# A change to a kernel

A Trainium2 kernel in raw Bass. Each change is traced through the code before it is run; then its result is given, and at the end why.

## The inputs

From the reference program:

~~~python
kernel_name = 'mk_macaron_d1_jaxref_r8_c6a4de'
~~~

The reference program's inputs, by name, type and shape:

~~~text
L0_attn_x: float32 [8, 1024, 128]
L0_attn_Wq: float32 [128, 128]
L0_attn_Wk: float32 [128, 128]
L0_attn_Wv: float32 [128, 128]
L0_attn_Wo: float32 [128, 128]
L0_attn_bo: float32 [128]
L0_ffn_Wg: float32 [8, 128, 512]
L0_ffn_Wu: float32 [8, 128, 512]
L0_ffn_Wd: float32 [8, 512, 128]
~~~

## The kernel

This version passes the check below. Parts that the changes do not touch are left out, as marked.

~~~python
from collections import defaultdict
from contextlib import ExitStack
import concourse.bass as bass
from concourse import mybir
P = 128
F32 = mybir.dt.float32
F16 = mybir.dt.float16
BF16 = mybir.dt.bfloat16
I32 = mybir.dt.int32
ALU = mybir.AluOpType
ACT = mybir.ActivationFunctionType
AX = mybir.AxisListType
LN_EPS = 1e-5
ATT_EPS = 1e-5
HEADS = 16
W_EXP = 4
MIN_EXP = 40
H_EXP = 2 * (7 + W_EXP + 1) - 15
SQUARE_EXP = 20
F_EXP = 14
D_EXP = 8
F_H_EXP = 2 * (F_EXP + 4) - 15
EXP_MASK = 0x7F800000
LAG = 4
ATT_STEP = 102
NORM_LEAD = 15
OWED = {-3: 1, -2: 2, -1: 3, 0: 4, 1: 1, 2: -1, 3: -1, 4: -1, 5: -1}
QUIET = range(-4, 1)
TURNED = 8
SPARE = 680
ROWS_FROM = 20
def macaron_program(nc, x_d, wq_d, wk_d, wv_d, wo_d, bo_d, wg_d, wu_d, wd_d, out_d):
    B, L, E = x_d.shape
    X, _, FF = wg_d.shape
    D = E // HEADS
    T = 512
    TT = T // P
    BB = L // T
    NB = B * BB
    SL = FF // P
    NC = X * SL
    NP = 4
    CUTS = (0, SL, 2 * SL, 4 * SL, NC)
    NZ = len(CUTS) - 1
    assert E == P and BB == 2 and FF % P == 0 and L % T == 0 and X % NP == 0
    MAXIMA = [(1, "root_power", 3), (2, "root_unscale", 3), (2, "root_scale", 3), (3, "group_scales", 1), (3, "w_max", (0, 2)), (2, "w_max", (2, 1)), (7, "w_scale", 4), (8, "w_max", (1, 2)), (9, "w_max", (2, 2)),
# ... lines 47 to 49 left out
    WARM = (9, 1, 1)
    SPREADS = [(3, 3), (5, 4), (11, 5), (25, 6)]
    LATE = {("g", 1): 3, ("u", 1): 4, ("d", 1): 9, ("g", 2): 12, ("u", 2): 13, ("g", 3): 15, ("u", 3): 16, ("d", 2): 17}
    VECTOR_LOW = {(w, x): SL * x + (16 if x >= 4 else 8) + v for w, v in (("g", -5), ("u", -4), ("d", 1)) for x in range(4 - (w == "d"), X)}
# ... lines 54 to 58 left out
    NS = len(segs)
    NU = NS * NC
# ... lines 61 to 69 left out
    NE = len(parts)
    R0 = 2 * NZ - 2
    NF, N_ALL = seg_end[0], seg_end[1]
# ... lines 73 to 75 left out
    def room(t, n):
        share = {t: min(n, SPARE - load[t])}
        if share[t] < min(n, 192):
            return None
        while sum(share.values()) < n:
            t += 1
            share[t] = min(n - sum(share.values()), SPARE)
            if load[t] + share[t] > SPARE:
                return None
        return share
# ... lines 86 to 91 left out
        for u, part in share.items():
# ... lines 93 to 98 left out
    def gpsimd(t, kind, i, units):
        while any(t + k in pair for k in range(units)):
            t += 1
        pair.update({t + k: "pool" for k in range(units)})
        pool_at[t].append((kind, i))
        return t + units
    def take(t, kind, i, then=None):
        while t in held or t + 1 in held or (then and room(t + 1, T + 64) is None):
            t += 1
        held[t] = held[t + 1] = (kind, i)
        pe_at[t].append((kind, i))
        if then:
            vector(t + 1, then, i, T + 64)
        return t
    normed = {"": 0, "att_": 0}
    def layer_norm(t, i, of):
        t = vector(t, of + "stats", i, SPARE)
        t = vector(t, of + "aggr", i, SPARE // 2)
        pool_at[t].append((of + "rstd", i))
        t = max(t + 2, normed[of])
        for j in range(TT):
            act_at[t + j].append((of + "norm", TT * i + j))
        act_at[t + TT].append((of + "hi", i))
        t = gpsimd(t + TT + 1, of + "lo", i, 1)
        sp_at[t].append((of + "T", i))
        normed[of] = t
        return t + 1
    evacs = []
    def results(t, e):
        evacs.append((t - 1, "down", e))
        t = vector(t, "turn", e, T + 64)
        sp_at[t].append(("turn_out", e))
        pool_at[t + 3].append(("resid", e))
        return t + 6
    load.update({t: -(T + 64) for t in range(NF)})
    def first_use(x):
        return units.index((0, SL * x))
# ... lines 136 to 153 left out
    def blocks_of(b):
        return range(b * BB, (b + 1) * BB)
# ... lines 156 to 212 left out
        for half in range(2):
# ... lines 214 to 216 left out
        for half in range(2):
# ... lines 218 to 262 left out
    FIRST, LAST = -1, NU + LAG + 8
# ... lines 264 to 269 left out
    down_in, made = defaultdict(list), 0
# ... lines 271 to 282 left out
    with ExitStack() as ctx:
        def sb(name, shape, dt=F32):
            return ctx.enter_context(nc.sbuf_tensor(name, shape, dt))
        wg_hi, wg_lo = sb("wg_hi", [P, NC * P], F16), sb("wg_lo", [P, NC * P], F16)
        wu_hi, wu_lo = sb("wu_hi", [P, NC * P], F16), sb("wu_lo", [P, NC * P], F16)
        wd_hi, wd_lo = sb("wd_hi", [P, NC * P], F16), sb("wd_lo", [P, NC * P], F16)
        x_tok = sb("x_tok", [P, NB * TT, E])
        n_raw = NC * P
        NR = 3
# ... lines 292 to 294 left out
        raw_g, raw_u, raw_d = (arena[:, i * n_raw:(i + 1) * n_raw] for i in range(3))
        part, at = {}, 0
# ... lines 297 to 303 left out
        def ring(name, i):
            return part[name][:, i % NR * L:(i % NR + 1) * L]
        NHF = 4
        def h_sb(n):
            return arena[:, 3 * n_raw + n % NHF * T:3 * n_raw + (n % NHF + 1) * T]
        silu_sb = sb("silu_sb", [P, 3, T])
        NH = 8
# ... lines 311 to 313 left out
        NX = 2
        xn, xa = sb("xn", [P, NX, 2, T], F16), sb("xa", [P, BB, 2, T], F16)
        xn_hi, xn_lo, xa_hi, xa_lo = xn[:, :, 0, :], xn[:, :, 1, :], xa[:, :, 0, :], xa[:, :, 1, :]
        xn_tok = sb("xn_tok", [P, 2, T])
        half_tok = sb("half_tok", [P, 4, 2, T], F16)
        stats = sb("stats", [P, 4, TT, 6])
        mean_var = sb("mean_var", [P, 4, TT, 2])
        var_eps, rstd = sb("var_eps", [P, 4, TT]), sb("rstd", [P, 4, TT])
        shift = sb("shift", [P, 4, TT])
        minus_half = sb("minus_half", [P, TT])
        ident, ones = sb("ident", [P, P]), sb("ones", [P, P])
# ... lines 325 to 332 left out
        def col(i):
            return scal[:, i:i + 1]
        def cells(j, k, m=1):
            return scal[:, 16 * j + k:16 * j + k + m]
        amax_row, amax_all, pow2, scale, unscale = ([cells(j, k) for k in range(16)] for j in range(5))
        G, U, DN, Q, K, V, O = (0, 3, 6, 9), (1, 4, 7, 10), (2, 5, 8, 11), 12, 13, 14, 15
        def zone(x):
            return sum(SL * x >= cut for cut in CUTS[1:-1])
        h_first, h_scale, gu_unscale = ([col(80 + NZ * j + z) for z in range(NZ)] for j in range(3))
        out_scale, out_rec, att_eps = [col(92 + z) for z in range(NZ + 1)], col(97), col(98)
        out_unscale, bo_col = col(99), col(100)
        def group(n):
            return sum(units[n][1] >= cut for cut in CUTS[1:-1])
        raw_of = (raw_g, raw_u, raw_d)
        PIECES = [(0, 1), (1, 2), (2, 4), (4, 6), (6, 8)]
        def piece(w, i):
            a, b = PIECES[i]
            return raw_of[w][:, a * FF:b * FF]
        psum = [ctx.enter_context(nc.psum_tensor(f"bank{i}", [P, T], F32)) for i in range(8)]
        NG, NUP = 3, 3
        gate_ps, up_ps, down_ps, misc_ps = psum[0:3], psum[3:6], psum[6], psum[7]
        rep_d = nc.dram_tensor("rep_scratch", (B, 2, P, L), F32, kind="Internal").ap()
        term_d = nc.dram_tensor("term_scratch", (B, D, P, P), F32, kind="Internal").ap()
        turn_d = nc.dram_tensor("turn_scratch", (NE + NB, T, E), F32, kind="Internal").ap()
        rden_d = nc.dram_tensor("rden_scratch", (B, HEADS, L), F32, kind="Internal").ap()
        sems = {}
        def sem(name):
            if name not in sems:
                sems[name] = ctx.enter_context(nc.semaphore(name))
            return sems[name]
        x_rows = x_d.rearrange("b l e -> (b l) e")
        out_rows = out_d.rearrange("b l e -> (b l) e")
        def block_rows(rows, blk):
            return rows[blk * T:(blk + 1) * T, :].rearrange("(t p) e -> p t e", p=P)
        def x_block(blk):
            return x_tok[:, blk * TT:(blk + 1) * TT, :]
        def x_flat(blk):
            return x_block(blk).rearrange("p t e -> p (t e)")
        def cols(j, n=T):
            return slice(j * n, (j + 1) * n)
        def by_vector(w, x):
            return x == 0 or (w, x) in VECTOR_LOW
        def low_of(w, x):
            return sem(f"w{w}_lo" if by_vector(w, x) else f"w{w}_lo_pool")
        def low_count(w, x):
            return sum(by_vector(w, y) == by_vector(w, x) for y in range(x + 1))
        SPREAD = [(0, 1), (1, 1), (2, 1), (3, 2), (5, 1), (6, 3), (9, 3)]
        NROOT = 4
        def scaled_by(w, z):
            return "gud".index(w) + 1 if z == 0 else z + 3 + (w == "d" or z > 1)
        def top_half(j):
            return amax_row[j].bitcast(BF16)[:, 1:2].to_broadcast([P, P])
        def added(r):
            return 16 * (r // D * (D - 1) + r % D)
# ... lines 387 to 389 left out
            def load_x(blk):
                sp.dma_start(x_block(blk), block_rows(x_rows, blk)).then_inc(sem(f"x_in{blk}"), 16)
            def turn_out(kind, i, to):
                sp.wait_ge(sem("turn"), evac[kind, i])
                for k in range(P // Q32):
                    sp.dma_start(turn_d[to, :, cols(k, Q32)].rearrange("(s p) n -> p s n", p=Q32),
                                 turn_sb[cols(k, Q32), :].rearrange("p (s n) -> p s n", n=Q32)
                                 ).then_inc(sem("turn_out"), 16)
            load_x(0)
            def load_w(w, i):
                pair = slice(*PIECES[i])
                if w < 2:
                    sp.dma_start(piece(w, i).rearrange("p (x f) -> p x f", f=FF),
                                 (wg_d, wu_d)[w][pair, :, :].rearrange("x e f -> e x f")).then_inc(sem(f"w{w}_in{i}"), 16)
                else:
                    sp.dma_start(piece(w, i).rearrange("p (c e) -> p c e", e=E),
                                 wd_d[pair, :, :].rearrange("x (j p) e -> p (x j) e", p=P)).then_inc(sem(f"w{w}_in{i}"), 16)
# ... lines 407 to 491 left out
        def _(pe):
            def take_turn(kind, i):
                before = turn[kind, i] - 1
                if before >= 0:
                    was, k = turns[before]
                    pe.wait_ge(sem(consumer[was]), k + 1)
            def spread(i):
                k, m = SPREAD[i]
                if i < NROOT:
                    pe.wait_ge(sem("w_square"), k + m)
                elif i < NROOT + 2:
                    pe.wait_ge(sem("w_max"), 3 * (i - NROOT) + 1)
                else:
                    pe.wait_ge(sem("w_row"), 1)
                if i >= NROOT:
                    take_turn("spread", i)
                elif i:
                    pe.wait_ge(sem("root_power"), i)
                for j in range(m):
                    if i < NROOT:
                        made = pe.matmul(misc_ps[:, k + j:k + j + 1], ones_half[:, :], amax_row[k + j].bitcast(BF16)[:, 1:2], start=True, stop=True)
                        continue
                    made = pe.matmul(misc_ps[:, cols(j, P)], top_half(k + j), ident_half[:, :], start=True, stop=True)
                made.then_inc(sem("spread"), 1)
            def norm_T(s):
                if s:
                    pe.wait_ge(sem("lo_first"), 1)
                    pe.wait_ge(sem("norm_late"), 6)
                for t in range(TT):
                    if s == 0:
                        pe.wait_ge(sem(("norm", "norm_late")[t // 2]), t % 2 + 1)
                    made = pe.transpose(down_ps[:, cols(t, P)], xn_tok[:, 0, cols(t, P)], ident[:, :])
                made.then_inc(sem("norm_T"), 1)
            def firsts():
                pe.wait_ge(sem("xn_hi"), 1)
                for n in range(NG):
                    if n == 0:
                        pe.wait_ge(sem("wg_first"), 1)
                    elif n == NG - 1:
                        pe.wait_ge(sem("wg_hi"), 1)
                    pe.matmul(gate_ps[n][:, :], wg_hi[:, cols(n, P)], xn_hi[:, 0, :], start=True, stop=False)
                spread(1)
                pe.wait_ge(sem("wg_lo"), 1)
                for n in range(NG):
                    pe.matmul(gate_ps[n][:, :], wg_lo[:, cols(n, P)], xn_hi[:, 0, :], start=False, stop=False)
                spread(2)
                pe.wait_ge(sem("lo_first"), 1)
                for n in range(NG):
                    pe.matmul(gate_ps[n][:, :], wg_hi[:, cols(n, P)], xn_lo[:, 0, :], start=False, stop=True).then_inc(sem("gate"), 1)
                for n in range(NG):
                    if n == 0:
                        pe.wait_ge(sem("wu_first"), 1)
                    elif n == NG - 1:
                        pe.wait_ge(sem("wu_hi"), 1)
                    pe.matmul(up_ps[n][:, :], wu_hi[:, cols(n, P)], xn_hi[:, 0, :], start=True, stop=False)
                    pe.matmul(up_ps[n][:, :], wu_hi[:, cols(n, P)], xn_lo[:, 0, :], start=False, stop=False)
                norm_T(1)
                pe.wait_ge(sem("wu_lo"), 1)
                for n in range(NG):
                    pe.matmul(up_ps[n][:, :], wu_lo[:, cols(n, P)], xn_hi[:, 0, :], start=False, stop=True).then_inc(sem("up"), 1)
            def gate_high(n):
                s, c = units[n]
                i, bank = s % NX, gate_ps[n % NG]
                if c == 0:
                    pe.wait_ge(sem("lo_first"), 2) if s == 1 else pe.wait_ge(sem(f"xn_T{i}"), 16 * (s // NX))
                if s == 0 and c % SL == 0:
                    pe.wait_ge(sem("wg_hi"), c // SL + 1)
                if n >= NG:
                    pe.wait_ge(sem("silu"), n - NG + 1)
                pe.matmul(bank[:, :], wg_hi[:, cols(c, P)], xn_hi[:, i, :], start=True, stop=False)
                pe.matmul(bank[:, :], wg_hi[:, cols(c, P)], xn_lo[:, i, :], start=False, stop=False)
            def gate_low(n):
                s, c = units[n]
                if s == 0 and c % SL == 0:
                    pe.wait_ge(low_of("g", c // SL), low_count("g", c // SL))
                pe.matmul(gate_ps[n % NG][:, :], wg_lo[:, cols(c, P)], xn_hi[:, s % NX, :], start=False, stop=True
                          ).then_inc(sem("gate"), 1)
            def up(n):
                s, c = units[n]
                i, bank = s % NX, up_ps[n % NUP]
                if s == 0 and c % SL == 0:
                    pe.wait_ge(sem("wu_hi"), c // SL + 1)
                if n >= NF + NUP:
                    pe.wait_ge(sem("h_lo"), n - NUP - NF + 1)
                elif n >= NUP:
                    pe.wait_ge(sem("h"), n - NUP + 1)
                pe.matmul(bank[:, :], wu_hi[:, cols(c, P)], xn_hi[:, i, :], start=True, stop=False)
                pe.matmul(bank[:, :], wu_hi[:, cols(c, P)], xn_lo[:, i, :], start=False, stop=False)
                if s == 0 and c % SL == 0:
                    pe.wait_ge(low_of("u", c // SL), low_count("u", c // SL))
                pe.matmul(bank[:, :], wu_lo[:, cols(c, P)], xn_hi[:, i, :], start=False, stop=True).then_inc(sem("up"), 1)
            def down(n):
                s, c = units[n]
# ... lines 585 to 591 left out
                if s == 0 and c % SL == 0:
                    pe.wait_ge(sem("wd_hi"), c // SL + 1)
                if n == 0:
                    pe.wait_ge(sem("lo_first"), 2)
                if n and n in starts:
                    k = starts.index(n)
                    pe.wait_ge(sem("down_add"), k) if k <= 2 * NZ else pe.wait_ge(sem("down_evac"), k - 2 * NZ)
                first, last = n in starts, n + 1 in ends_at
                if n >= starts[-1]:
# ... lines 601 to 614 left out
                if s == 0 and c % SL == 0:
                    pe.wait_ge(low_of("d", c // SL), low_count("d", c // SL))
                pe.matmul(down_ps[:, :], wd_lo[:, cols(c, P)], h_hi[:, i, :], start=False, stop=last
                          ).then_inc(sem("down"), 1)
            def down_rows(n, half):
                c, i = units[n][1], n % NH
                first, last = n in starts, n + 1 in ends_at
                for t in (2 * half, 2 * half + 1):
                    out = (misc_ps, down_ps)[half][:, cols(t, P)]
                    pe.matmul(out, h_hi[:, i, cols(t, P)], wd_hi[:, cols(c, P)],
                              start=first and t % 2 == 0, stop=False)
                    pe.matmul(out, h_lo[:, i, cols(t, P)], wd_hi[:, cols(c, P)], start=False, stop=False)
                    made = pe.matmul(out, h_hi[:, i, cols(t, P)], wd_lo[:, cols(c, P)], start=False, stop=last and t % 2 == 1)
                return made
            def project(w, j):
                pe.matmul(misc_ps[:, :], watt_hi[w], xa_hi[:, j, :], start=True, stop=False)
                pe.matmul(misc_ps[:, :], watt_hi[w], xa_lo[:, j, :], start=False, stop=False)
                return pe.matmul(misc_ps[:, :], watt_lo[w], xa_hi[:, j, :], start=False, stop=True)
            def idle(k):
                for _ in range(k):
                    pe.matmul(gate_ps[0][:, 0:P], ones[:, :], ones[:, :], start=True, stop=True)
# ... lines 636 to 638 left out
            spread(0)
            idle(WARM[1])
            norm_T(0)
            idle(WARM[2])
            firsts()
            for n in range(FIRST, LAST):
                if NG <= n < NU:
# ... lines 646 to 683 left out
        def _(act):
            def norm(blk, t, k, out, of=0):
                act.activation(xn_tok[:, of, cols(t, P)], x_tok[:, blk * TT + t, :], ACT.Identity,
                               bias=shift[:, k, t:t + 1], scale=rstd[:, k, t:t + 1]).then_inc(sem(out), 1)
            def weight_high(w, hi, raw, of, x):
                z = zone(x)
                act.wait_ge(sem("w_scale"), scaled_by(w, z))
                act.activation(hi[:, cols(x, FF)], raw[:, cols(x, FF)], ACT.Copy, scale=scale[of[z]]
                               ).then_inc(sem(f"w{w}_hi"), 1)
                if not by_vector(w, x):
                    act.activation(raw[:, cols(x, FF)], raw[:, cols(x, FF)], ACT.Copy, scale=scale[of[z]]
                                   ).then_inc(sem(f"w{w}_scaled"), 1)
            def square(j):
                x, w = divmod(j, 3)
                act.wait_ge(sem(f"w{w}_in{x}"), 16)
                if j:
                    act.wait_ge(sem("w_square"), j)
                act.activation(down_sb[:, :], raw_of[w][:, cols(x, FF)], ACT.Square, scale=2.0 ** -SQUARE_EXP,
                               accum_out=amax_row[j]).then_inc(sem("w_square"), 1)
            def silu(n):
                act.wait_ge(sem("gate"), n + 1)
                if n >= 3:
                    act.wait_ge(sem("h"), n - 2)
                act.activation(silu_sb[:, n % 3, :], gate_ps[n % NG][:, :], ACT.Silu, scale=unscale[G[group(n)]]
                               ).then_inc(sem("silu"), 1)
            def high(n):
                act.wait_ge(sem("h"), n + 1)
                if n >= NH:
                    act.wait_ge(sem("down"), n - NH + 1)
                act.activation(h_hi[:, n % NH, :], up_ps[n % NUP][:, :] if n >= NF else h_sb(n), ACT.Copy).then_inc(sem("h_hi"), 1)
            def down_evac(e):
                act.wait_ge(sem("down"), ends_at[e])
                act.wait_ge(sem("turn"), evac["down", e] - 1)
                act.wait_ge(sem("out_scale"), NZ + 1)
                act.activation(down_sb[:, :], down_ps[:, :], ACT.Copy, scale=out_scale[NZ]).then_inc(sem("down_evac"), 1)
            act.wait_ge(sem("pool_half"), 1)
            act.activation(warm[:, :], minus_half[:, :], ACT.Silu)
            square(G[0])
            act.wait_ge(sem("shift"), 1)
            for t in range(2):
                norm(0, t, 0, "norm")
            act.wait_ge(sem("w_scale"), 1)
            j = cols(1, FF // 2)
            act.activation(wg_hi[:, j], raw_g[:, j], ACT.Copy, scale=scale[G[0]]).then_inc(sem("wg_hi"), 1)
            act.wait_ge(sem("norm_T"), 1)
            act.activation(xn_hi[:, 0, :], down_ps[:, :], ACT.Copy).then_inc(sem("xn_hi"), 1)
            square(U[0])
            square(DN[0])
            act.wait_ge(sem("w_scale"), 2)
            for half, made in ((0, "wu_first"), (1, "wu_hi")):
                j = cols(half, FF // 2)
                act.activation(wu_hi[:, j], raw_u[:, j], ACT.Copy, scale=scale[U[0]]).then_inc(sem(made), 1)
            weight_high("d", wd_hi, raw_d, DN, 0)
            silu(0)
            silu(1)
            square(G[1])
            act.wait_ge(sem("norm_T"), 2)
            act.activation(xn_hi[:, 1, :], down_ps[:, :], ACT.Copy).then_inc(sem("xn_hi"), 1)
            square(U[1])
            silu(2)
            for n in range(FIRST, LAST):
                if n - LAG in ends_at[2 * NZ:-1]:
                    down_evac(ends_at.index(n - LAG))
# ... lines 747 to 750 left out
                for kind, i in act_at[n]:
# ... lines 752 to 757 left out
                    elif kind == "norm":
                        k, t = divmod(i, TT)
                        if t == 0:
                            act.wait_ge(sem("shift"), k)
                            act.wait_ge(sem("lo"), k - 2) if k > 2 else act.wait_ge(sem("norm_T"), k)
                        norm(segs[k][1], t, k % 2, "norm")
                    elif kind == "hi":
                        act.wait_ge(sem("norm"), TT * (i - 1) + 2)
                        if i >= 4:
                            act.wait_ge(sem(f"xn_T{i % NX}"), 16 * ((i - 2) // NX))
                        act.activation(half_tok[:, i % 2, 0, :], xn_tok[:, 0, :], ACT.Copy).then_inc(sem("hi"), 1)
                    elif kind == "att_norm":
                        a, t = divmod(i, TT)
# ... lines 771 to 775 left out
                    elif kind == "att_hi":
                        act.wait_ge(sem("att_norm"), TT * (i + 1))
                        if i >= BB:
                            act.wait_ge(sem(f"xa_T{i % BB}"), 16 * (i // BB))
                        act.activation(half_tok[:, 2 + i % 2, 0, :], xn_tok[:, 1, :], ACT.Copy).then_inc(sem("att_hi"), 1)
                    elif kind == "k_evac":
                        b, j = divmod(i, BB)
# ... lines 783 to 787 left out
                        act.activation(ka[:, cols(j)], misc_ps[:, :], ACT.Copy, scale=unscale[K])
                        act.activation(kl[:, cols(j)], misc_ps[:, :], ACT.Relu, scale=unscale[K]).then_inc(sem("k_evac"), 1)
                    elif kind == "q_evac":
                        b, j = divmod(i, BB)
# ... lines 792 to 795 left out
                        act.activation(qa[:, cols(j)], misc_ps[:, :], ACT.Copy, scale=unscale[Q])
                        act.activation(ql[:, cols(j)], misc_ps[:, :], ACT.Relu, scale=unscale[Q]).then_inc(sem("q_evac"), 1)
                    elif kind == "v_evac":
                        b, j = divmod(i, BB)
                        act.wait_ge(sem("proj_v"), i + 1)
                        if b > 1:
                            act.wait_ge(sem("k_v"), BB * D * (b - 1))
                        act.activation(v_T[:, cols(b % 2 * BB + j)], misc_ps[:, :], ACT.Copy).then_inc(sem("v_evac"), 1)
                    elif kind == "out_hi":
                        act.wait_ge(sem("att_out"), BB * (i // BB + 1))
                        j = cols(i % BB)
                        act.activation(out_hi[:, j], num[:, j], ACT.Copy).then_inc(sem("out_hi"), 1)
                    elif kind == "wo_evac":
                        act.wait_ge(sem("wo"), i + 1)
# ... lines 810 to 828 left out
        def _(dve):
            def norm_stats(blk, k, out):
                for t in range(TT):
                    made = dve.bn_stats(stats[:, k, t, :], x_tok[:, blk * TT + t, :])
                made.then_inc(sem(out), 1)
            def norm_aggr(k, done, value, out):
                dve.wait_ge(sem(done), value)
                for t in range(TT):
                    made = dve.bn_aggr(mean_var[:, k, t, :], stats[:, k, t, :])
                made.then_inc(sem(out), 1)
            def piece_max(w, i, to):
                dve.wait_ge(sem(f"w{w}_in{i}"), 16)
                dve.tensor_reduce(to, piece(w, i), AX.X, ALU.max, apply_absolute_value=True).then_inc(sem("w_max"), 1)
            def norm_eps(blk, part, value):
                dve.wait_ge(sem("mean_lead"), value)
                dve.tensor_scalar(var_eps[:, blk, part], mean_var[:, blk, part, 1], LN_EPS, None, ALU.add).then_inc(sem("eps_lead"), 1)
            def norm_shift():
                dve.wait_ge(sem("rstd_lead"), 1)
                dve.scalar_tensor_tensor(shift[:, 0, 0:2], mean_var[:, 0, 0:2, 0], -1.0, rstd[:, 0, 0:2],
                                         ALU.mult, ALU.mult).then_inc(sem("shift"), 1)
            def norm_late(blk, t):
                dve.wait_ge(sem("rstd_lead"), 2 * blk + t // 2 + 1)
                if blk:
                    dve.wait_ge(sem("norm_T"), 1)
                dve.tensor_scalar(xn_tok[:, 0, cols(t, P)], x_tok[:, blk * TT + t, :], mean_var[:, blk, t, 0:1],
                                  rstd[:, blk, t:t + 1], ALU.subtract, ALU.mult).then_inc(sem("norm_late"), 1)
            def lead_stats(blk, t):
                return dve.bn_stats(stats[:, blk, t, :], x_tok[:, blk * TT + t, :])
            def lead_aggr(blk, t):
                return dve.bn_aggr(mean_var[:, blk, t, :], stats[:, blk, t, :])
            def row_maxima(i):
                k, m = SPREAD[i]
                dve.wait_ge(sem("w_max"), 10)
                dve.tensor_reduce(cells(0, k, m), amax_part[:, :, :], AX.X, ALU.max).then_inc(sem("w_row"), 1)
            def root_power(i):
                k, m = SPREAD[i]
                dve.wait_ge(sem("spread"), i + 1)
                for j in range(m):
                    made = dve.tensor_scalar(pow2[k + j].bitcast(I32), misc_ps[:, k + j:k + j + 1].bitcast(I32), 24, 23,
                                             ALU.logical_shift_right, ALU.logical_shift_left)
                made.then_inc(sem("root_power"), 1)
            def root_unscale(i):
                k, m = SPREAD[i]
                dve.wait_ge(sem("root_power"), i + 1)
                for j in range(k, k + m):
                    made = dve.tensor_scalar(unscale[j], pow2[j], 2.0 ** -124, 2.0 ** (64 + SQUARE_EXP - F_EXP), ALU.max, ALU.mult)
                made.then_inc(sem("root_unscale"), 1)
            def root_scale(i):
                k, m = SPREAD[i]
                dve.wait_ge(sem("root_unscale"), i + 1)
                dve.reciprocal(cells(3, k, m), cells(4, k, m)).then_inc(sem("w_scale"), 1)
# ... lines 880 to 895 left out
            def weight_scale(i):
                dve.wait_ge(sem("spread"), i + 1)
                take_scale(*SPREAD[i], "w_scale")
            def group_scales(z):
                dve.wait_ge(sem("w_scale"), scaled_by("u", z))
                exp = F_H_EXP if z < 2 else H_EXP
                dve.tensor_scalar(h_first[z], scale[G[z]], 2.0 ** -exp, None, ALU.mult)
                dve.tensor_scalar(gu_unscale[z], unscale[G[z]], unscale[U[z]], 0.5 * 2.0 ** exp, ALU.mult, ALU.mult
                                  ).then_inc(sem("h_first"), 1)
            def group_out(z):
                dve.wait_ge(sem("w_scale"), scaled_by("d", z))
                dve.wait_ge(sem("h_first"), z + 1)
                dve.tensor_scalar(out_scale[z], gu_unscale[z], unscale[DN[z]], None, ALU.mult).then_inc(sem("out_scale"), 1)
            def weight_low(w, hi, lo, raw, of, x):
                dve.wait_ge(sem(f"w{w}_hi"), x + 1)
                dve.scalar_tensor_tensor(lo[:, cols(x, FF)], raw[:, cols(x, FF)], scale[of[zone(x)]], hi[:, cols(x, FF)],
                                         ALU.mult, ALU.subtract).then_inc(low_of(w, x), 1)
            def h(n):
                dve.wait_ge(sem("silu"), n + 1)
                dve.wait_ge(sem("up"), n + 1)
                if n in starts[0:2 * NZ:2]:
                    dve.wait_ge(sem("h_first"), group(n) + 1)
                elif n == N_ALL:
                    dve.wait_ge(sem("h_scales"), 1)
                if NHF <= n < NF:
                    dve.wait_ge(sem("h_lo_first"), n - NHF + 1)
                dve.scalar_tensor_tensor(up_ps[n % NUP][:, :] if n >= NF else h_sb(n), silu_sb[:, n % 3, :],
                                         (h_scale if n >= N_ALL else h_first)[group(n)],
                                         up_ps[n % NUP][:, :],
                                         ALU.mult, ALU.mult).then_inc(sem("h"), 1)
            def low(n):
                dve.wait_ge(sem("h_hi"), n + 1)
                for j, made in ((slice(0, T), "h_lo"),) if n < NU - 1 else ((cols(0, T // 2), "h_lo_half"), (cols(1, T // 2), "h_lo")):
                    dve.tensor_tensor(h_lo[:, n % NH, j], up_ps[n % NUP][:, j], h_hi[:, n % NH, j], ALU.subtract
                                      ).then_inc(sem(made), 1)
            def down_add(e):
# ... lines 932 to 935 left out
                if z == 0:
                    dve.wait_ge(sem("wu_hi"), 1)
                    dve.tensor_scalar(total, down_ps[:, :], out_scale[z], None, ALU.mult).then_inc(sem("down_add"), 1)
                    return
                dve.wait_ge(sem("down_add"), e - 1)
# ... lines 941 to 944 left out
                dve.scalar_tensor_tensor(down_sb[:, :] if e >= R0 else total, down_ps[:, :], out_scale[z], total,
                                         ALU.mult, ALU.add).then_inc(sem("down_add"), 1)
            def turn_squares(kind, i):
                if evac[kind, i] > 1:
                    dve.wait_ge(sem("turn_out"), 16 * (P // Q32) * (evac[kind, i] - 1))
                dve.transpose(turn_sb[:, :], down_sb[:, :]).then_inc(sem("turn"), 1)
# ... lines 951 to 956 left out
            lead_aggr(0, 0)
            lead_aggr(0, 1).then_inc(sem("mean_lead"), 1)
            lead_stats(0, 3).then_inc(sem("stats"), 1)
            norm_eps(0, slice(0, 2), 1)
            dve.wait_ge(sem("stats"), 1)
            lead_aggr(0, 2)
            lead_aggr(0, 3).then_inc(sem("mean_lead"), 1)
            norm_eps(0, slice(2, 4), 2)
            norm_shift()
            root_power(0)
            dve.wait_ge(sem("x_in1"), 16)
            lead_stats(1, 0)
            root_unscale(0)
            lead_stats(1, 1).then_inc(sem("stats_lead"), 1)
            root_scale(0)
            norm_late(0, 2)
            norm_late(0, 3)
            dve.wait_ge(sem("stats_lead"), 2)
            lead_aggr(1, 0)
            lead_aggr(1, 1).then_inc(sem("mean_lead"), 1)
            j = cols(0, FF // 2)
            dve.wait_ge(sem("w_scale"), 1)
            dve.tensor_scalar(wg_hi[:, j], raw_g[:, j], scale[G[0]], None, ALU.mult).then_inc(sem("wg_first"), 1)
            norm_eps(1, slice(0, 2), 3)
            dve.wait_ge(sem("wg_first"), 1)
            weight_low("g", wg_hi, wg_lo, raw_g, G, 0)
            dve.wait_ge(sem("xn_hi"), 1)
            dve.tensor_tensor(xn_lo[:, 0, :], down_ps[:, :], xn_hi[:, 0, :], ALU.subtract).then_inc(sem("lo_first"), 1)
            lead_stats(1, 2)
            root_power(1)
            lead_stats(1, 3).then_inc(sem("stats"), 1)
            root_unscale(1)
            lead_aggr(1, 2)
            root_scale(1)
            dve.wait_ge(sem("stats"), 2)
            lead_aggr(1, 3).then_inc(sem("mean_lead"), 1)
            norm_late(1, 0)
            norm_eps(1, slice(2, 4), 4)
            norm_late(1, 1)
            root_power(2)
            group_scales(0)
            root_unscale(2)
            root_scale(2)
            group_out(0)
            norm_late(1, 2)
            norm_late(1, 3)
            weight_low("u", wu_hi, wu_lo, raw_u, U, 0)
            weight_low("d", wd_hi, wd_lo, raw_d, DN, 0)
            h(0)
            dve.wait_ge(sem("xn_hi"), 2)
            dve.tensor_tensor(xn_lo[:, 1, :], down_ps[:, :], xn_hi[:, 1, :], ALU.subtract).then_inc(sem("lo_first"), 1)
            h(1)
            for n in range(FIRST, LAST):
                if 2 <= n < NU:
# ... lines 1011 to 1015 left out
                for kind, i in dve_at[n]:
# ... lines 1017 to 1040 left out
                    elif kind == "h_scales":
                        dve.wait_ge(sem("out_scale"), NZ)
                        dve.tensor_reduce(out_scale[NZ], scal[:, 92:92 + NZ], AX.X, ALU.max).then_inc(sem("out_scale"), 1)
                        dve.wait_ge(sem("out_scale"), NZ + 1)
                        dve.reciprocal(out_rec, out_scale[NZ]).then_inc(sem("out_rec"), 1)
# ... lines 1046 to 1125 left out
                    elif kind == "watt_lo":
                        dve.wait_ge(sem("watt_hi"), i + 1)
                        dve.scalar_tensor_tensor(watt_half[:, 4 + i, :], watt_raw[i][:, :], scale[Q + i], watt_half[:, i, :],
                                                 ALU.mult, ALU.subtract).then_inc(sem("watt_lo"), 1)
        @block.gpsimd
        def _(pool):
            def row_scale(k, of, i):
                pool.wait_ge(sem(of + "mean_var"), i + 1 if of else i - 1)
                pool.tensor_scalar(var_eps[:, k, :], mean_var[:, k, :, 1], LN_EPS, None, ALU.add).then_inc(sem("pool_step"), 1)
                pool.tensor_scalar(shift[:, k, :], mean_var[:, k, :, 0], -1.0, None, ALU.mult)
                chain["step"] += 1
                pool.wait_ge(sem("pool_step"), chain["step"])
                pool.tensor_tensor(rstd[:, k, :], var_eps[:, k, :], minus_half[:, :], ALU.pow).then_inc(sem("pool_step"), 1)
                chain["step"] += 1
                pool.wait_ge(sem("pool_step"), chain["step"])
                pool.tensor_tensor(shift[:, k, :], shift[:, k, :], rstd[:, k, :], ALU.mult).then_inc(sem(of + "shift"), 1)
            chain = {"step": 0}
            def weight_low(w, hi, lo, raw, x):
                pool.wait_ge(sem(f"w{w}_scaled"), low_count(w, x))
                pool.tensor_tensor(lo[:, cols(x, FF)], raw[:, cols(x, FF)], hi[:, cols(x, FF)], ALU.subtract
                                   ).then_inc(low_of(w, x), 1)
            def low(n):
                pool.wait_ge(sem("h_hi"), n + 1)
                if n >= NH:
                    pool.wait_ge(sem("down"), n - NH + 1)
                pool.tensor_tensor(h_lo[:, n % NH, :], h_sb(n), h_hi[:, n % NH, :], ALU.subtract).then_inc(sem("h_lo_first"), 1)
            pool.memset(ident[:, :], 0.0).then_inc(sem("pool_zero"), 1)
            pool.memset(ident_half[:, :], 0.0).then_inc(sem("pool_zero"), 1)
            pool.memset(ones[:, :], 1.0)
# ... lines 1155 to 1163 left out
            for step, (k, part) in enumerate((k, cols(half, 2)) for k in range(2) for half in range(2)):
                pool.wait_ge(sem("eps_lead"), step + 1)
                pool.tensor_tensor(rstd[:, k, part], var_eps[:, k, part], minus_half[:, part], ALU.pow).then_inc(sem("rstd_lead"), 1)
            for n in range(FIRST, LAST):
                if 0 <= n - 1 < NF:
                    low(n - 1)
                for kind, i in pool_at[n]:
# ... lines 1171 to 1191 left out
                    elif kind == "att_lo":
                        pool.wait_ge(sem("att_hi"), i + 1)
                        pool.tensor_tensor(half_tok[:, 2 + i % 2, 1, :], xn_tok[:, 1, :], half_tok[:, 2 + i % 2, 0, :],
                                           ALU.subtract).then_inc(sem("att_lo"), 1)
                    elif kind == "att_resid":
                        pool.wait_ge(sem("turn_out"), 16 * (P // Q32) * evac["wo", i])
# ... lines 1198 to 1244 left out
_INS = ['L0_attn_x', 'L0_attn_Wq', 'L0_attn_Wk', 'L0_attn_Wv', 'L0_attn_Wo', 'L0_attn_bo',
        'L0_ffn_Wg', 'L0_ffn_Wu', 'L0_ffn_Wd']
def kernel(**inputs):
# ... lines 1248 to 1253 left out
    for name in _INS:
        a = _np.ascontiguousarray(inputs[name])
        arrays[f"in_{name}"] = a
        args.append(nc.dram_tensor(f"in_{name}", a.shape, _mybir.dt.from_np(a.dtype), kind="ExternalInput").ap())
    shape = inputs['L0_attn_x'].shape
    out = nc.dram_tensor("out_0", shape, _mybir.dt.float32, kind="ExternalOutput").ap()
# ... lines 1260 to 1263 left out
~~~

## The check

Each version is built for the chip and then run in the instruction-level simulator with its race detector on. The run must end, and the outputs must be finite and agree with the reference within bounds. A version can fail by a data race, a semaphore race, a deadlock, NaN or inf, wrong values, a read of memory that it has not written, or a refusal by the build. The simulator fills memory that was never written with NaN and refuses most reads of bytes that still belong to an earlier tile.

## Change 1, to the kernel above

~~~diff
--- before.py
+++ after.py
@@ -315,6 +315,7 @@
         xn, xa = sb("xn", [P, NX, 2, T], F16), sb("xa", [P, BB, 2, T], F16)
         xn_hi, xn_lo, xa_hi, xa_lo = xn[:, :, 0, :], xn[:, :, 1, :], xa[:, :, 0, :], xa[:, :, 1, :]
         xn_tok = sb("xn_tok", [P, 2, T])
+        x_T = xn_tok[:, 1, :]
         half_tok = sb("half_tok", [P, 4, 2, T], F16)
         stats = sb("stats", [P, 4, TT, 6])
         mean_var = sb("mean_var", [P, 4, TT, 2])
@@ -350,6 +351,7 @@
             return raw_of[w][:, a * FF:b * FF]
         psum = [ctx.enter_context(nc.psum_tensor(f"bank{i}", [P, T], F32)) for i in range(8)]
         NG, NUP = 3, 3
+        N32 = 3
         gate_ps, up_ps, down_ps, misc_ps = psum[0:3], psum[3:6], psum[6], psum[7]
         rep_d = nc.dram_tensor("rep_scratch", (B, 2, P, L), F32, kind="Internal").ap()
         term_d = nc.dram_tensor("term_scratch", (B, D, P, P), F32, kind="Internal").ap()
@@ -515,54 +517,61 @@
                 made.then_inc(sem("spread"), 1)
             def norm_T(s):
                 if s:
-                    pe.wait_ge(sem("lo_first"), 1)
-                    pe.wait_ge(sem("norm_late"), 6)
+                    pe.wait_ge(sem("x_T_first"), 1)
+                    pe.wait_ge(sem("norm_late"), 7)
                 for t in range(TT):
                     if s == 0:
-                        pe.wait_ge(sem(("norm", "norm_late")[t // 2]), t % 2 + 1)
-                    made = pe.transpose(down_ps[:, cols(t, P)], xn_tok[:, 0, cols(t, P)], ident[:, :])
+                        pe.wait_ge(sem("norm_late" if t else "norm"), max(t, 1))
+                    bank = up_ps[NUP - 1] if s == 0 and t >= TT // 2 else down_ps
+                    made = pe.transpose(bank[:, cols(t, P)], xn_tok[:, 0, cols(t, P)], ident[:, :])
+                    if s == 0 and t == TT // 2 - 1:
+                        made.then_inc(sem("norm_half"), 1)
                 made.then_inc(sem("norm_T"), 1)
+            def gate_raw(n, part, start, stop):
+                return pe.matmul(gate_ps[n % NG][:, part], raw_g[:, cols(n, P)], x_T[:, part], start=start, stop=stop)
             def firsts():
+                pe.wait_ge(sem("w0_in0"), 16)
+                pe.wait_ge(sem("x_T_first"), 1)
+                for n in range(NG):
+                    gate_raw(n, cols(0, T // 2), True, False)
+                spread(1)
+                pe.wait_ge(sem("x_T_second"), 1)
+                for n in range(NG):
+                    gate_raw(n, cols(1, T // 2), False, True).then_inc(sem("gate"), 1)
                 pe.wait_ge(sem("xn_hi"), 1)
-                for n in range(NG):
-                    if n == 0:
-                        pe.wait_ge(sem("wg_first"), 1)
-                    elif n == NG - 1:
-                        pe.wait_ge(sem("wg_hi"), 1)
-                    pe.matmul(gate_ps[n][:, :], wg_hi[:, cols(n, P)], xn_hi[:, 0, :], start=True, stop=False)
-                spread(1)
-                pe.wait_ge(sem("wg_lo"), 1)
-                for n in range(NG):
-                    pe.matmul(gate_ps[n][:, :], wg_lo[:, cols(n, P)], xn_hi[:, 0, :], start=False, stop=False)
-                spread(2)
-                pe.wait_ge(sem("lo_first"), 1)
-                for n in range(NG):
-                    pe.matmul(gate_ps[n][:, :], wg_hi[:, cols(n, P)], xn_lo[:, 0, :], start=False, stop=True).then_inc(sem("gate"), 1)
                 for n in range(NG):
                     if n == 0:
                         pe.wait_ge(sem("wu_first"), 1)
                     elif n == NG - 1:
                         pe.wait_ge(sem("wu_hi"), 1)
                     pe.matmul(up_ps[n][:, :], wu_hi[:, cols(n, P)], xn_hi[:, 0, :], start=True, stop=False)
+                spread(2)
+                pe.wait_ge(sem("lo_first"), 1)
+                for n in range(NG):
                     pe.matmul(up_ps[n][:, :], wu_hi[:, cols(n, P)], xn_lo[:, 0, :], start=False, stop=False)
-                norm_T(1)
                 pe.wait_ge(sem("wu_lo"), 1)
                 for n in range(NG):
                     pe.matmul(up_ps[n][:, :], wu_lo[:, cols(n, P)], xn_hi[:, 0, :], start=False, stop=True).then_inc(sem("up"), 1)
+                norm_T(1)
             def gate_high(n):
                 s, c = units[n]
                 i, bank = s % NX, gate_ps[n % NG]
                 if c == 0:
-                    pe.wait_ge(sem("lo_first"), 2) if s == 1 else pe.wait_ge(sem(f"xn_T{i}"), 16 * (s // NX))
-                if s == 0 and c % SL == 0:
+                    pe.wait_ge(sem("lo_second"), 1) if s == 1 else pe.wait_ge(sem(f"xn_T{i}"), 16 * (s // NX))
+                if s == 0 and c % SL == 0 or n == N32:
                     pe.wait_ge(sem("wg_hi"), c // SL + 1)
                 if n >= NG:
                     pe.wait_ge(sem("silu"), n - NG + 1)
+                if n < N32:
+                    return
                 pe.matmul(bank[:, :], wg_hi[:, cols(c, P)], xn_hi[:, i, :], start=True, stop=False)
                 pe.matmul(bank[:, :], wg_hi[:, cols(c, P)], xn_lo[:, i, :], start=False, stop=False)
             def gate_low(n):
                 s, c = units[n]
-                if s == 0 and c % SL == 0:
+                if n < N32:
+                    gate_raw(n, slice(0, T), True, True).then_inc(sem("gate"), 1)
+                    return
+                if s == 0 and c % SL == 0 or n == N32:
                     pe.wait_ge(low_of("g", c // SL), low_count("g", c // SL))
                 pe.matmul(gate_ps[n % NG][:, :], wg_lo[:, cols(c, P)], xn_hi[:, s % NX, :], start=False, stop=True
                           ).then_inc(sem("gate"), 1)
@@ -592,7 +601,7 @@
                 if s == 0 and c % SL == 0:
                     pe.wait_ge(sem("wd_hi"), c // SL + 1)
                 if n == 0:
-                    pe.wait_ge(sem("lo_first"), 2)
+                    pe.wait_ge(sem("lo_second"), 1)
                 if n and n in starts:
                     k = starts.index(n)
                     pe.wait_ge(sem("down_add"), k) if k <= 2 * NZ else pe.wait_ge(sem("down_evac"), k - 2 * NZ)
@@ -639,7 +648,6 @@
             spread(0)
             idle(WARM[1])
             norm_T(0)
-            idle(WARM[2])
             firsts()
             for n in range(FIRST, LAST):
                 if NG <= n < NU:
@@ -704,7 +712,7 @@
                 act.wait_ge(sem("gate"), n + 1)
                 if n >= 3:
                     act.wait_ge(sem("h"), n - 2)
-                act.activation(silu_sb[:, n % 3, :], gate_ps[n % NG][:, :], ACT.Silu, scale=unscale[G[group(n)]]
+                act.activation(silu_sb[:, n % 3, :], gate_ps[n % NG][:, :], ACT.Silu, scale=unscale[G[group(n)]] if n >= N32 else 1.0
                                ).then_inc(sem("silu"), 1)
             def high(n):
                 act.wait_ge(sem("h"), n + 1)
@@ -720,27 +728,27 @@
             act.activation(warm[:, :], minus_half[:, :], ACT.Silu)
             square(G[0])
             act.wait_ge(sem("shift"), 1)
-            for t in range(2):
-                norm(0, t, 0, "norm")
-            act.wait_ge(sem("w_scale"), 1)
-            j = cols(1, FF // 2)
-            act.activation(wg_hi[:, j], raw_g[:, j], ACT.Copy, scale=scale[G[0]]).then_inc(sem("wg_hi"), 1)
-            act.wait_ge(sem("norm_T"), 1)
-            act.activation(xn_hi[:, 0, :], down_ps[:, :], ACT.Copy).then_inc(sem("xn_hi"), 1)
+            norm(0, 0, 0, "norm")
+            act.wait_ge(sem("norm_half"), 1)
+            j = cols(0, T // 2)
+            act.activation(x_T[:, j], down_ps[:, j], ACT.Copy).then_inc(sem("x_T_first"), 1)
             square(U[0])
+            act.wait_ge(sem("x_T_first"), 1)
+            act.wait_ge(sem("x_T_second"), 1)
+            act.activation(xn_hi[:, 0, :], x_T, ACT.Copy).then_inc(sem("xn_hi"), 1)
             square(DN[0])
             act.wait_ge(sem("w_scale"), 2)
-            for half, made in ((0, "wu_first"), (1, "wu_hi")):
-                j = cols(half, FF // 2)
-                act.activation(wu_hi[:, j], raw_u[:, j], ACT.Copy, scale=scale[U[0]]).then_inc(sem(made), 1)
-            weight_high("d", wd_hi, raw_d, DN, 0)
+            j = cols(1, FF // 2)
+            act.activation(wu_hi[:, j], raw_u[:, j], ACT.Copy, scale=scale[U[0]]).then_inc(sem("wu_hi"), 1)
+            weight_high("g", wg_hi, raw_g, G, 0)
             silu(0)
             silu(1)
-            square(G[1])
+            weight_high("d", wd_hi, raw_d, DN, 0)
+            silu(2)
             act.wait_ge(sem("norm_T"), 2)
             act.activation(xn_hi[:, 1, :], down_ps[:, :], ACT.Copy).then_inc(sem("xn_hi"), 1)
+            square(G[1])
             square(U[1])
-            silu(2)
             for n in range(FIRST, LAST):
                 if n - LAG in ends_at[2 * NZ:-1]:
                     down_evac(ends_at.index(n - LAG))
@@ -762,7 +770,7 @@
                             act.wait_ge(sem("lo"), k - 2) if k > 2 else act.wait_ge(sem("norm_T"), k)
                         norm(segs[k][1], t, k % 2, "norm")
                     elif kind == "hi":
-                        act.wait_ge(sem("norm"), TT * (i - 1) + 2)
+                        act.wait_ge(sem("norm"), TT * (i - 1) + 1)
                         if i >= 4:
                             act.wait_ge(sem(f"xn_T{i % NX}"), 16 * ((i - 2) // NX))
                         act.activation(half_tok[:, i % 2, 0, :], xn_tok[:, 0, :], ACT.Copy).then_inc(sem("hi"), 1)
@@ -963,48 +971,50 @@
             lead_aggr(0, 3).then_inc(sem("mean_lead"), 1)
             norm_eps(0, slice(2, 4), 2)
             norm_shift()
-            root_power(0)
+            norm_late(0, 1)
             dve.wait_ge(sem("x_in1"), 16)
             lead_stats(1, 0)
-            root_unscale(0)
             lead_stats(1, 1).then_inc(sem("stats_lead"), 1)
-            root_scale(0)
             norm_late(0, 2)
             norm_late(0, 3)
+            root_power(0)
             dve.wait_ge(sem("stats_lead"), 2)
             lead_aggr(1, 0)
             lead_aggr(1, 1).then_inc(sem("mean_lead"), 1)
-            j = cols(0, FF // 2)
-            dve.wait_ge(sem("w_scale"), 1)
-            dve.tensor_scalar(wg_hi[:, j], raw_g[:, j], scale[G[0]], None, ALU.mult).then_inc(sem("wg_first"), 1)
+            dve.wait_ge(sem("norm_T"), 1)
+            j = cols(1, T // 2)
+            dve.tensor_copy(x_T[:, j], up_ps[NUP - 1][:, j]).then_inc(sem("x_T_second"), 1)
+            root_unscale(0)
             norm_eps(1, slice(0, 2), 3)
-            dve.wait_ge(sem("wg_first"), 1)
-            weight_low("g", wg_hi, wg_lo, raw_g, G, 0)
-            dve.wait_ge(sem("xn_hi"), 1)
-            dve.tensor_tensor(xn_lo[:, 0, :], down_ps[:, :], xn_hi[:, 0, :], ALU.subtract).then_inc(sem("lo_first"), 1)
+            root_scale(0)
+            root_power(1)
             lead_stats(1, 2)
-            root_power(1)
+            root_unscale(1)
             lead_stats(1, 3).then_inc(sem("stats"), 1)
-            root_unscale(1)
-            lead_aggr(1, 2)
             root_scale(1)
             dve.wait_ge(sem("stats"), 2)
+            lead_aggr(1, 2)
+            j = cols(0, FF // 2)
+            dve.wait_ge(sem("w_scale"), 2)
+            dve.tensor_scalar(wu_hi[:, j], raw_u[:, j], scale[U[0]], None, ALU.mult).then_inc(sem("wu_first"), 1)
             lead_aggr(1, 3).then_inc(sem("mean_lead"), 1)
             norm_late(1, 0)
+            norm_late(1, 1)
             norm_eps(1, slice(2, 4), 4)
-            norm_late(1, 1)
+            dve.wait_ge(sem("wu_first"), 1)
+            weight_low("u", wu_hi, wu_lo, raw_u, U, 0)
+            group_scales(0)
             root_power(2)
-            group_scales(0)
+            weight_low("g", wg_hi, wg_lo, raw_g, G, 0)
             root_unscale(2)
+            norm_late(1, 2)
             root_scale(2)
-            group_out(0)
-            norm_late(1, 2)
             norm_late(1, 3)
-            weight_low("u", wu_hi, wu_lo, raw_u, U, 0)
-            weight_low("d", wd_hi, wd_lo, raw_d, DN, 0)
             h(0)
             dve.wait_ge(sem("xn_hi"), 2)
-            dve.tensor_tensor(xn_lo[:, 1, :], down_ps[:, :], xn_hi[:, 1, :], ALU.subtract).then_inc(sem("lo_first"), 1)
+            dve.tensor_tensor(xn_lo[:, 1, :], down_ps[:, :], xn_hi[:, 1, :], ALU.subtract).then_inc(sem("lo_second"), 1)
+            group_out(0)
+            weight_low("d", wd_hi, wd_lo, raw_d, DN, 0)
             h(1)
             for n in range(FIRST, LAST):
                 if 2 <= n < NU:
@@ -1164,6 +1174,9 @@
             for step, (k, part) in enumerate((k, cols(half, 2)) for k in range(2) for half in range(2)):
                 pool.wait_ge(sem("eps_lead"), step + 1)
                 pool.tensor_tensor(rstd[:, k, part], var_eps[:, k, part], minus_half[:, part], ALU.pow).then_inc(sem("rstd_lead"), 1)
+                if step == 2:
+                    pool.wait_ge(sem("xn_hi"), 1)
+                    pool.tensor_tensor(xn_lo[:, 0, :], x_T, xn_hi[:, 0, :], ALU.subtract).then_inc(sem("lo_first"), 1)
             for n in range(FIRST, LAST):
                 if 0 <= n - 1 < NF:
                     low(n - 1)
~~~

### Trace

1. Hunks in order.
- `x_T` names `xn_tok[:, 1, :]`, fp32 [128, 512], and `N32 = 3` is added.
- `norm_T`: t=0,1 go to `down_ps`, t=2,3 of s=0 to `up_ps[2]`. New semaphore `norm_half`, new thresholds on `norm` and `norm_late`.
- `firsts`: gate units 0..2 become fp32 matmuls of `raw_g` by `x_T`, in two column halves. The up matmuls are regrouped and `norm_T(1)` moves to the end.
- `gate_high`, `gate_low`, `down`: `lo_second` replaces `lo_first` 2, with extra weight waits at n=3.
- `idle(WARM[2])` goes.
- ACT: silu scale 1.0 for n<3, one lead norm instead of two, half of the `x_T` copy, weight work reordered, and the `hi` threshold lowered by 1.
- DVE: `norm_late(0, 1)`, the other `x_T` half, `wu_first` and a new order.
- Pool: `xn_lo[:, 0, :]` after step 2.

2. Transpose of block 0. ACT's `norm(0, 0, 0, "norm")` gives `norm`=1. DVE's `norm_late(0,1)`, `(0,2)`, `(0,3)` give `norm_late`=1,2,3. PE waits `norm`>=1, then `norm_late`>=1,2,3 through `max(t, 1)`, so each column block has its own writer counted. Does `norm_late(0,1)` have its statistics? `norm_eps(0, slice(0, 2), 1)` waited for `mean_lead` 1, and the helper waits for `rstd_lead` 1. Both operands are covered.

3. PSUM banks there. After t=1 `norm_half` fires and ACT reads `down_ps[:, 0:256]` while PE writes t=2,3. The Trainium skill's PSUM page makes any two engines in one bank and quadrant a collision even at disjoint columns. PE is in `up_ps[2]` by then, a different bank. DVE reads `up_ps[2][:, 256:512]` after `norm_T` 1, exactly the columns of t=2,3. PE next writes that bank at up n=2, after `xn_hi` 1. ACT makes that increment after `act.wait_ge(sem("x_T_second"), 1)`, hence after the DVE read.

4. Who frees `down_ps` for `norm_T(1)`? Its only reader in block 0 is now the ACT half copy, and `pe.wait_ge(sem("x_T_first"), 1)` counts it. `xn_tok[:, 0]` is rewritten by `norm_late(1, t)`, which waits `norm_T` 1. `norm_late` totals 3+4=7, the new threshold.

5. Gate halves. For n=0..2 the first half has start=True, stop=False; the second has start=False, stop=True on columns 256..511. Would the second half add to old contents? The PSUM page says the start clears the written bits of the whole 2 KiB bank, so columns 256..511 are overwritten. `down_rows` likewise starts one column block and writes the next with start=False. `gate` is incremented only on the second half: 1,2,3. `spread(1)` in between touches only `misc_ps`.
Operands: `raw_g` is covered by `w0_in0` 16, and units 0..2 lie inside piece 0, since the old code split FF into halves of two units. Both are fp32 in SBUF, output 256 columns. Chunk 0 is `by_vector`, so ACT never rescales `raw_g` in place under PE.

6. Scaling. `gate_ps` for n<3 is now the unscaled gate, and silu uses 1.0. Does `h` rely on the gate's PSUM scale? `h` multiplies `silu_sb`, `h_first` and `up_ps`. The old silu already applied `unscale[G]`, so `silu_sb` has the same meaning as before. The factor `scale[G]` in `h_first` is cancelled in `gu_unscale` and needs no change.

7. Waiting chain, followed as a possible cycle.
- DVE `root_power(0)` needs `spread` 1, which PE issues before `norm_T(0)` from `w_square` 1.
- PE `spread(1)` needs `w_square` 2 (ACT `square(U[0])`, after the half copy) and `root_power` 1 (issued before DVE's `norm_T` wait).
- DVE writes `x_T_second`; its `root_power(1)` then needs `spread` 2, already reachable.
- ACT gives `xn_hi` 1, `square(DN[0])`, then waits `w_scale` 2, from DVE `root_scale(0)` and `root_scale(1)`, with no ACT dependence beyond `w_square` 2.
- PE up n=0 needs `wu_first` (DVE), n=2 needs `wu_hi` (ACT); `spread(2)` needs `w_square` 3 and `root_power` 2. All are earlier.
- DVE `weight_low("u")` needs `wu_hi` 1, `root_power(2)` needs `spread` 3, `weight_low("g")` needs `wg_hi` 1 from ACT's full-width `weight_high("g", ...)`, which needs only `w_scale` 1.
- Pool after step 2 waits `xn_hi` 1, then does step 3. `norm_late(1,0)` and `(1,1)` need `rstd_lead` 3, incremented before that wait; `(1,2)` needs 4, after it. `xn_hi` needs none of those. No cycle.
- ACT `weight_high("d")` needs `w_scale` 3 from `root_scale(2)`, which sits before `h(0)`. Then `silu(2)`, `norm_T` 2, `xn_hi` 2, and DVE proceeds to `lo_second`, `group_out(0)`, `weight_low("d")`, `h(1)`. The chain runs out.

8. Reads by DVE that lost or changed a fence. `raw_u` for `wu_first`: DVE never waits `w1_in0` in these lines, but `spread` 2 carries `w_square` 2, which followed ACT's wait on `w1_in0`. `scale[U[0]]`: `w_scale` 2 is waited. `lead_aggr(1, 2)` now follows `stats` 2. `norm_late(1,2)` follows `norm_eps(..., 4)`, which waits for `mean_lead` 4. `weight_low("u")` waits both `wu_first` and `wu_hi`, covering both halves.

9. Pool's subtraction: three SBUF operands, so it is legal for GpSimd, which cannot touch PSUM. `xn_hi` 1 implies both halves of `x_T`, because ACT waited for its own `x_T_first` and DVE's `x_T_second` before reading. PE waits `lo_first` 1 before using `xn_lo`. `lo_first` now has only Pool as incrementer and `lo_second` only DVE, so neither threshold can be met by a foreign increment.

10. Removed waits for wg. `wg_lo`, `wg_hi` and `wg_first` left `firsts`. Unit 3 is the first to read `wg_hi` and `wg_lo`: `or n == N32` gives `wg_hi`>=1 and `low_of("g", 0)`>=1. Unit 4 waits for count 2. `gate_high(3)` also waits `silu` 1 before overwriting `gate_ps[0]`.

11. Reuse of `x_T` by `att_norm` on ACT (its waits are partly unseen). Readers are PE, Pool and ACT. ACT passed `gate` 3 at `silu(2)` and `norm_T` 2, and PE issued `norm_T(1)` after waiting `lo_first` 1. Hence all readers are finished before the ACT loop begins.

12. Block 1 and later counts. DVE reads `down_ps` after `xn_hi` 2, so after ACT's read; PE `down(0)` waits `lo_second` 1. For `hi` with i=2, `norm` is 1+4=5 = `TT * (i - 1) + 1`. For `norm` k=2, `norm_T` 2 covers the overwrite of `xn_tok[:, 0]`. Pool's rewriting of slot 0 of `shift` follows its `xn_hi` wait, which is after ACT's `norm(0, 0)`.

13. Weighing: no fault was met. The riskiest new access is `x_T` in memory later written by `att_norm`; it is closed by `silu(2)` together with `act.wait_ge(sem("norm_T"), 2)`. Next is the half-bank start=False write, closed by the bank-wide clear. `down`, `down_add` and the SP lines are partly unseen and could hold a stale threshold, but nothing printed points to one. The forecast is that the version passes.

Verdict before the run: it passes the check (chance of passing: 88 in 100).

### Result

The version passed the check.

## Why change 1 passed

A near version deadlocked:

~~~text
DeadlockException: Deadlock detected!
simulate(): machine quiescent with 47 timeline(s) still parked — deadlock:
  core 0 I-14277: parked on SemWait { wait: SyncWait { sync_type: semaphore, id: 174, ant_name: Some("norm"), wait_mode: sem_ge_imm, wait_value: Some(6), wait_reg: None }, receive_overhead_ns: 8 }
  core 0 I-1792: parked on SemWait { wait: SyncWait { sync_type: semaphore, id: 205, ant_name: Some("h_lo"), wait_mode: sem_ge_imm, wait_value: Some(9), wait_reg: None }, receive_overhead_ns: 29 }
~~~

From that version to this one:

~~~diff
--- before.py
+++ after.py
@@ -771,5 +771,5 @@
                         norm(segs[k][1], t, k % 2, "norm")
                     elif kind == "hi":
-                        act.wait_ge(sem("norm"), TT * (i - 1) + 2)
+                        act.wait_ge(sem("norm"), TT * (i - 1) + 1)
                         if i >= 4:
                             act.wait_ge(sem(f"xn_T{i % NX}"), 16 * ((i - 2) // NX))
~~~

The place most easily broken is the cumulative count on `norm`. ACT used to issue two lead normalisations into it. Now it issues one, `norm(0, 0, 0, "norm")`, and block 0's second tile moves to DVE's `norm_late(0, 1)`, which increments `norm_late`.

Each segment from segment 2 on adds TT = 4. When ACT reaches `hi` with i=2, `norm` therefore stands at 1 + 4 = 5. The new wait, `TT * (i - 1) + 1`, asks for exactly 5, and for i=3 it asks for 9.

The near version differs only by keeping `+ 2`. It asks for 6, which is the value on `norm` where I-14277 is parked. The printed increments of `norm` all come from ACT, and segment 3's `norm` work stands behind that wait on the same in-order queue, so 6 can never arrive.

The second park, I-1792 on `h_lo` at 9, matches PE's `up`. DVE's `low` needs `h_hi` from the stopped ACT, so this one is likely a consequence.

The rule comes from the code: a cumulative threshold must be at least the count after the increment it relies on, and must not exceed what can be issued while the wait stands. The deadlock comes from the message.

The trace in hindsight. The forecast was right. Step 12 decided it: it recounted `hi` at i=2 as 1+4=5, the very value that the near version overshoots.

One side remark is false, without effect on the forecast: step 10's "Unit 4 waits for count 2". The list of units is left out, but `R0 = 2 * NZ - 2` and `starts[0:2 * NZ:2]` show that segments 0 and 1 alternate zone by zone. Unit 4 is therefore segment 1's first unit, with c=0, and waits for `lo_second`. Chunk 1 is first read at unit 8, which waits for `wg_hi` 2.

Step 13 ranked `x_T` and the half-bank write above this count, though the count is what a neighbouring version got wrong. Step 11 rested partly on left-out `att_norm` waits, and step 13 left `down`, `down_add` and the SP lines open. The pass settles those doubts for the simulator; a chip was not run.

To carry over. When a change moves one increment of a cumulative semaphore to another semaphore, recount every later threshold on the old one, including those inside the main loop, at its first trip.
